# A change to a kernel

A Trainium2 kernel in Tile. Each change is traced through the code before it is run; then its result is given, and at the end why.

## The inputs

The reference program's inputs, by name, type and shape:

~~~text
L0_attn_x: float32 [2, 2048, 256]
L0_attn_Wq: float32 [3, 256, 256]
L0_attn_bq: float32 [3, 256]
L0_attn_Wk: float32 [3, 256, 256]
L0_attn_bk: float32 [3, 256]
L0_attn_Wv: float32 [3, 256, 256]
L0_attn_bv: float32 [3, 256]
L0_attn_Wo: float32 [3, 256, 256]
L0_attn_bo: float32 [3, 256]
L0_attn_omega: float32 [3, 16, 8]
L0_attn_ln1_g: float32 [3, 256]
L0_attn_ln1_b: float32 [3, 256]
L0_attn_ln2_g: float32 [3, 256]
L0_attn_ln2_b: float32 [3, 256]
L0_attn_W1: float32 [3, 256, 1024]
L0_attn_bf1: float32 [3, 1024]
L0_attn_W2: float32 [3, 1024, 256]
L0_attn_bf2: float32 [3, 256]
L0_ffn_wqkv: float32 [2, 256, 1536]
L0_ffn_q_scale: float32 [2, 64]
L0_ffn_k_scale: float32 [2, 64]
L0_ffn_wo: float32 [2, 512, 256]
L0_ffn_ln_g: float32 [2, 256]
L0_ffn_ln_b: float32 [2, 256]
L0_ffn_w1: float32 [2, 256, 1364]
L0_ffn_b1: float32 [2, 1364]
L0_ffn_w2: float32 [2, 682, 256]
L0_ffn_b2: float32 [2, 256]
L0_c: float32 [2, 256]
L0_wmod: float32 [256, 1536]
~~~

## The kernel

This version passes the check below. Parts that the changes do not touch are left out, as marked.

~~~python
from contextlib import ExitStack
import concourse.bass as bass
import concourse.tile as tile
from concourse import mybir
from concourse._compat import with_exitstack
F32 = mybir.dt.float32
AF = mybir.ActivationFunctionType
ALU = mybir.AluOpType
AX = mybir.AxisListType
PSUM = bass.MemoryType.PSUM
P = 128
KT = 2
TB = 512
NCH = TB // P
TA = 256
NCA = TA // P
EPS = 1e-5
C_ID, C_CAUS, C_MEAN, C_NH, C_HM, C_HM2, C_WIN, C_END = 0, 128, 256, 384, 512, 520, 536, 792
V_C = 0
V_A = 4
VA = {"bq": 0, "bk": 2, "bo": 4, "g1": 6, "b1": 8, "g2": 10, "b2": 12, "bf1": 14, "bf2": 22}
VA_N = 24
V_F = V_A + 3 * VA_N
VF = {"lg": 0, "lb": 2, "b1a": 4, "b1g": 10, "b2": 16}
VF_N = 18
V_END = V_F + 2 * VF_N
HID_CH = [128] * 5 + [42]
@with_exitstack
def block_kernel(ctx: ExitStack, tc: tile.TileContext, t: dict, out: bass.AP):
    nc = tc.nc
    x_in = t["x"]
    B, S, D = x_in.shape
    NB = S // TB
    LA = t["Wq"].shape[0]
    DFF = t["W1"].shape[2]
    NF = DFF // P
    LF = t["wqkv"].shape[0]
    INNER = t["wo"].shape[1]
    HID = t["w2"].shape[1]
    NH = 8
    const = ctx.enter_context(tc.tile_pool(name="const", bufs=1))
    xdram = ctx.enter_context(tc.tile_pool(name="xdram", bufs=1, space=bass.MemoryType.DRAM))
    vec = const.tile([P, V_END], F32, name="vec")
    nc.sync.dma_start(vec, t["vecs"])
    cst = const.tile([P, C_END], F32, name="cst")
    nc.sync.dma_start(cst, t["consts"])
    ident = cst[:, C_ID : C_ID + P]
# ... lines 48 to 53 left out
    eps_t = const.tile([P, 1], F32, name="eps_t")
    nc.gpsimd.memset(eps_t, EPS)
    eps_d = const.tile([P, 1], F32, name="eps_d")
    nc.gpsimd.memset(eps_d, 16e-6)
    mhalf = const.tile([P, 16], F32, name="mhalf")
    nc.gpsimd.memset(mhalf, -0.5)
    mod = const.tile([P, 6, KT, B], F32, name="mod")
    omt = const.tile([P, LA, 2, 4, 2, 8], F32, name="omt")
    bvb = const.tile([P, LA, D], F32, name="bvb")
# ... lines 63 to 66 left out
    NROW = R_G0 + 4 * B
    nc.scalar.preload_act_table_set("natural_log_exp_and_others")
    done = set()
    def planned(jobs, at_once):
        jobs, live, held, now, count = iter(jobs), [], {}, 0.0, 0
        while True:
            while len(live) < at_once:
# ... lines 74 to 77 left out
                count += 1
            if not live:
                return
            e = min(
                e[:2] + [e] for e in live
                if held.get(e[3], e) is e and (e[4] is None or e[4] in done)
            )[2]
            if e[3]:
                held[e[3]] = e
            step = next(e[2], None)
            keep = step[2] if step and len(step) > 2 else None
            for k in [k for k, o in held.items() if o is e and k != keep]:
                del held[k]
            if step is None:
                live.remove(e)
                continue
            now = max(now, e[0]) + step[0]
            e[0] = now + step[1]
            e[3:] = list(step[2:]) + [None] * (4 - len(step))
    def woven(chains):
        chains, live, newest = iter(chains), [], None
        coming = next(chains, None)
        while coming or live:
            if coming and (newest is None or newest not in live or newest[1] >= coming[1]):
                newest = [coming[0], 0]
                live.append(newest)
                coming = next(chains, None)
            for e in list(live):
                e[1] += 1
                if next(e[0], live) is live:
                    live.remove(e)
    def parked(name, shape):
        return {
            (b, n): xdram.tile(shape, F32, tag=f"{name}{b}{n}", name=f"{name}{b}{n}")
            for b in range(B)
            for n in range(NB)
        }
    xmid = parked("x", [P, NCH, D])
    hmid = parked("h", [P, KT, TB])
    shared = ctx.enter_context(tc.tile_pool(name="wAF", bufs=1))
    ROOM = 3072
    nt = S // P
    NFH = len(HID_CH)
    def load_attn(l):
        wqkv = shared.tile([P, ROOM], F32, tag="wa0", name="wqkv").rearrange("p (k n) -> p k n", k=KT)
        nc.sync.dma_start(wqkv, t["wqkv"][l].rearrange("(k p) n -> p k n", p=P))
        room = shared.tile([P, ROOM], F32, tag="wb0", name="rsn_wo")
        rsn = room[:, : nt * P].rearrange("p (t i d) -> p t i d", i=2, d=64)
        nc.scalar.dma_start(rsn, t["rope_s"])
        room2 = shared.tile([P, ROOM], F32, tag="wa1", name="rc_qks")
# ... lines 128 to 135 left out
    def scale_tables(rc, rsn, qks):
        for hf in range(2):
            nc.gpsimd.tensor_tensor(
                rsn[:, :, :, 32 * hf : 32 * hf + 32],
                rsn[:, :, :, 32 * hf : 32 * hf + 32],
                qks[:, :, 32 * (1 - hf) : 32 * (1 - hf) + 32].unsqueeze(1).to_broadcast([P, nt, 2, 32]),
                ALU.mult,
            )
        nc.vector.tensor_tensor(rc, rc, qks.unsqueeze(1).to_broadcast([P, nt, 2, 64]), ALU.mult)
    AW, GW = HID_CH[0] * (NFH - 1), HID_CH[-1]
    G_AT = 64
    def load_mlp(l):
        W1W = 2 * AW + G_AT + GW
        w1 = shared.tile([P, ROOM], F32, tag="wb1", name="w1")[:, : KT * W1W].rearrange(
            "p (k n) -> p k n", k=KT
        )
        src = t["w1"][l].rearrange("(k p) n -> p k n", p=P)
        nc.gpsimd.memset(w1[:, :, 2 * AW + GW : 2 * AW + G_AT], 0.0)
        for dst, at, w in (
            (0, 0, AW), (AW, HID, AW), (2 * AW, AW, GW), (2 * AW + G_AT, HID + AW, GW)
        ):
            nc.sync.dma_start(w1[:, :, dst : dst + w], src[:, :, at : at + w])
        return w1
    def load_w2(pool, l):
        w2 = pool.tile([P, NFH, D], F32, tag="w2", name="w2")
        nc.scalar.dma_start(
            w2[:, : NFH - 1, :], t["w2"][l, :AW, :].rearrange("(k p) n -> p k n", p=P)
        )
        nc.scalar.dma_start(w2[:GW, NFH - 1, :], t["w2"][l, AW:, :])
        return w2
    attn_w, mlp_w = {}, {}
    with ExitStack() as c1:
        wp = c1.enter_context(tc.tile_pool(name="wA", bufs=1))
        psum = c1.enter_context(tc.tile_pool(name="psA", bufs=1, space=PSUM))
        brow = wp.tile([P, NROW, D], F32, name="brow")
        hp = c1.enter_context(tc.tile_pool(name="hA", bufs=3))
        work = c1.enter_context(tc.tile_pool(name="workA", bufs=2))
        def load_x(b, n):
            xin = work.tile([P, NCA, D], F32, tag="xin", name="xin", bufs=3)
            nc.sync.dma_start(
                xin, x_in[b, n * TA : (n + 1) * TA, :].rearrange("(c p) d -> p c d", p=P)
            )
            return xin
        def mm_tile(name):
            return psum.tile([P, TB], F32, tag="mm", name=name, bufs=3)
        with tc.tile_pool(name="pro", bufs=1) as pro:
            wmod = pro.tile([P, KT, 6 * D], F32, name="wmod")
# ... lines 183 to 185 left out
            om_rep = pro.tile([P, LA, 8], F32, name="om_rep")
            for h in range(8):
                nc.gpsimd.dma_start(om_rep[16 * h : 16 * h + 16], t["omega"].rearrange("l d m -> d l m"))
            W = {}
            for l in range(LA):
                pool = shared if l < 2 else wp
                wa = pool.tile([P, ROOM], F32, tag=f"wa{l}", name=f"wa{l}")
                wb = pool.tile([P, ROOM], F32, tag=f"wb{l}", name=f"wb{l}")
# ... lines 194 to 207 left out
            sg = pro.tile([P, KT * B], F32, name="sg")
# ... lines 209 to 212 left out
            cols = pro.tile([P, NROW, KT], F32, name="cols")
            def col(i, *parts):
                op = parts[2] if len(parts) > 2 else ALU.add
                if len(parts) == 1:
                    nc.vector.tensor_copy(cols[:, i, :], parts[0])
                else:
                    nc.vector.tensor_tensor(cols[:, i, :], parts[0], parts[1], op)
            def va(l, name):
                o = V_A + l * VA_N + VA[name]
                return vec[:, o : o + KT]
            def spread(lo, hi):
                for i in range(lo, hi, 2):
                    wide = pro.tile([P, 2 * KT, P], F32, tag="wide", name="wide", bufs=2)
# ... lines 226 to 242 left out
            pm = mm_tile("pm")
# ... lines 244 to 255 left out
            for i in (2, 5):
                sgn = pro.tile([P, KT, B], F32, name=f"sgn{i}")
                nc.vector.tensor_scalar(sgn, mod[:, i], 0.0, 2.0, ALU.is_ge, ALU.mult)
                nc.vector.tensor_scalar(sgn, sgn, -1.0, None, ALU.add)
                neg = pro.tile([P, KT, B], F32, name=f"neg{i}")
# ... lines 261 to 287 left out
        rp = c1.enter_context(tc.tile_pool(name="rA", bufs=2))
        fp = c1.enter_context(tc.tile_pool(name="featA", bufs=2))
        sp = c1.enter_context(tc.tile_pool(name="smallA", bufs=2))
        def normed(src):
            mv = sp.tile([P, NCA, 2], F32, tag="mv", name="mv")
            for c in range(NCA):
                bs = sp.tile([P, 6], F32, tag="bs", name="bs")
                nc.vector.bn_stats(bs, src[:, c, :])
                nc.vector.bn_aggr(mv[:, c, :], bs)
            rs = sp.tile([P, NCA], F32, tag="rs", name="rs")
            nc.scalar.activation(rs, mv[:, :, 1], AF.Ln, bias=eps_t)
            nc.scalar.activation(rs, rs, AF.Exp, scale=-0.5)
            dn = work.tile([P, NCA, D], F32, tag="dn", name="dn", bufs=3)
# ... lines 301 to 304 left out
            return dn
        def turned(dn, dst, gain, bias):
            tp = mm_tile("ntp").rearrange("p (k c) -> p k c", k=KT)
            for kt in range(KT):
                for c in range(NCA):
                    nc.tensor.transpose(
                        tp[:, kt, c * P : (c + 1) * P], dn[:, c, kt * P : (kt + 1) * P], ident
                    )
            for kt in range(KT):
                nc.scalar.activation(dst[:, kt, :], tp[:, kt, :], AF.Identity, bias=bias(kt), scale=gain(kt))
        def scaled(dn, gi, bi, plus=None):
            r = work.tile([P, NCA, D], F32, tag="res", name="res", bufs=6)
            add = brow[:, bi, :].unsqueeze(1).to_broadcast([P, NCA, D])
            if plus is not None:
                nc.gpsimd.tensor_tensor(plus, plus, add, ALU.add)
                add = plus
            nc.gpsimd.tensor_tensor(r, dn, brow[:, gi, :].unsqueeze(1).to_broadcast([P, NCA, D]), ALU.mult)
            nc.gpsimd.tensor_tensor(r, r, add, ALU.add)
            return r
        state = {}
        zsum = {}
        zero = rp.tile([P, 1], F32, tag="zero", name="zero", bufs=1)
        nc.gpsimd.memset(zero, 0.0)
        par = rp.tile([P, 2], F32, tag="par", name="par", bufs=1)
        nc.vector.tensor_reduce(par, hmask.rearrange("p (i q) -> p q i", q=2), AX.X, ALU.add)
        vpads = [
            rp.tile([P, NCA, 8, 4, 16], F32, tag=f"vp{i}", name=f"vp{i}", bufs=1) for i in range(2)
# ... lines 332 to 335 left out
        def favor_layer(b, n, l, h, hres):
            va = V_A + l * VA_N
            def v(name, i=0):
                return vec[:, va + VA[name] + i : va + VA[name] + i + 1]
            xs = {}
            for wn, bn in (("Wq", "bq"), ("Wk", "bk")):
                pq = mm_tile("pq").rearrange("p (g c) -> p g c", g=KT)
# ... lines 343 to 351 left out
                xs[wn] = fp.tile([P, 2, KT, TA], F32, tag="xs", name="xs", bufs=2)
# ... lines 353 to 378 left out
            for wn in ("Wq", "Wk"):
# ... lines 380 to 391 left out
                ft = fp.tile([P, KT, TA], F32, tag=f"f{wn}", name="ft", bufs=1)
# ... lines 393 to 395 left out
            qe = sp.tile([P, KT, 2, TA], F32, tag="qe", name="qe", bufs=1)
# ... lines 397 to 399 left out
            z = fp.tile([P, KT, TA], F32, tag="z", name="z", bufs=1)
# ... lines 401 to 410 left out
            zsum[b, l] = sp.tile([P, KT], F32, tag=f"z{b}{l}", name="zl")
# ... lines 412 to 417 left out
            ktm = fp.tile([P, NCA, KT, P], F32, tag="ktm", name="ktm", bufs=1)
            nc.scalar.copy(ktm, tk)
            def scores(c):
                cs = slice(c * P, (c + 1) * P)
                scs = [psum.tile([P, KT, 2, P], F32, tag="sc", name="sc", bufs=4) for _ in range(4)]
# ... lines 423 to 429 left out
                for i in range(4):
                    am = sp.tile([P, 2 * KT, P], F32, tag="att", name="att", bufs=8)
# ... lines 432 to 450 left out
            sm = sp.tile([P, NCA, KT, P], F32, tag="sum", name="sum", bufs=1)
# ... lines 452 to 460 left out
            else:
                half = sp.tile([P, KT, P], F32, tag="stm", name="sth")
# ... lines 463 to 469 left out
            rb = fp.tile([P, KT, TA], F32, tag="rb", name="rb", bufs=1)
# ... lines 471 to 473 left out
            nd = mm_tile("nd").rearrange("p (g c) -> p g c", g=KT)
            def from_states(c, first):
                for g in range(KT):
                    nc.tensor.matmul(
                        nd[:, g, c * P : (c + 1) * P],
                        states[c][:, g, :],
                        qf[:, g, c * P : (c + 1) * P],
                        start=first and g == 0,
                        stop=False,
                        skip_group_check=True,
                    )
            def from_values(c, first):
                for g in range(KT):
                    for q in range(2):
# ... lines 488 to 506 left out
            if old is None:
                state[b, l] = sp.tile([P, KT, P], F32, tag=f"st{b}{l}", name="st", bufs=1)
            nc.gpsimd.tensor_tensor(state[b, l], states[1], sm[:, 1], ALU.add)
            aT = fp.tile([P, KT, TA], F32, tag="aT", name="aT", bufs=1)
            nc.vector.tensor_tensor(aT, nd, rb, ALU.mult)
            yield 3.0, 1.2
            s = work.tile([P, NCA, D], F32, tag="s", name="s1")
            po = mm_tile("po").rearrange("p (c d) -> p c d", c=NCA)
# ... lines 515 to 527 left out
            h1 = hp.tile([P, KT, TA], F32, tag="h1", name="h1", bufs=3)
# ... lines 529 to 531 left out
            acc = psum.tile([P, NCA, D], F32, tag="acc", name="acc", bufs=1)
            fr = {}
            for f in range(NF + 1):
                if f < NF:
                    pf = psum.tile([P, TA], F32, tag="sc", name="pf", bufs=4)
# ... lines 537 to 544 left out
                    fr[f] = fp.tile([P, TA], F32, tag="fr", name="fr", bufs=3)
# ... lines 546 to 558 left out
            s = work.tile([P, NCA, D], F32, tag="s", name="s2")
# ... lines 560 to 565 left out
            h2 = hp.tile([P, KT, TA], F32, tag="h", name="h2")
# ... lines 567 to 570 left out
        def next_weights():
            late.append(0)
            if len(late) == B:
                attn_w[0] = load_attn(0)
                mlp_w[0] = load_mlp(0)
            elif len(late) == 2 * B:
                scale_tables(*attn_w[0][1:4])
        late = []
        def favor_block(b, n):
            dn = normed(early.pop(b) if n == 0 else load_x(b, n))
            yield 0.0, 4.0
            h = hp.tile([P, KT, TA], F32, tag="h", name="h0")
# ... lines 583 to 591 left out
            x1 = scaled(h, R_GE + b, R_BE + b, load_x(b, n))
            at = n * NCA % NCH
            blk = b, n * TA // TB
            nc.sync.dma_start(xmid[blk][:, at : at + NCA, :], x1)
            dn = normed(x1)
            yield 0.0, 7.0
            hm = hp.tile([P, KT, TA], F32, tag="hm", name="hm", bufs=1)
            turned(dn, hm, lambda k: mod[:, 4, k, b : b + 1], lambda k: mod[:, 3, k, b : b + 1])
            nc.sync.dma_start(hmid[blk][:, :, at * P : at * P + TA], hm)
            yield 0.5, 0.0
        with tc.manual_schedule(engines={mybir.EngineType.PE}):
            planned([favor_block(b, n) for n in range(S // TA) for b in range(B)], 4)
    with ExitStack() as c2:
        strm = c2.enter_context(tc.tile_pool(name="strm", bufs=2 * B * NB))
        wp = c2.enter_context(tc.tile_pool(name="wF", bufs=1))
        work = c2.enter_context(tc.tile_pool(name="workF", bufs=8))
        ap_ = c2.enter_context(tc.tile_pool(name="attF", bufs=2))
        psum = c2.enter_context(tc.tile_pool(name="psF", bufs=1, space=PSUM))
        def mm2(name):
            return psum.tile([P, TB], F32, tag="mm", name=name, bufs=2)
        def new_stream(b, n, before):
            s = strm.tile([P, 2 * TB + 1], F32, tag="s", name=f"s_{b}_{n}")
            if before is None:
                nc.gpsimd.memset(s[:, TB : TB + 1], 0.0)
            else:
                nc.gpsimd.tensor_copy(s[:, TB : TB + 1], before[:, 2 * TB : 2 * TB + 1])
            return s
        def rows(s):
            return [s[:, :TB], s[:, TB + 1 :]]
        entry = {}
        for b in range(B):
            for n in range(NB):
                s = new_stream(b, n, entry.get((b, n - 1)))
                for kt in range(KT):
                    nc.sync.dma_start(rows(s)[kt], hmid[b, n][:, kt, :])
                entry[b, n] = s
        win_r = wp.tile([P, 2 * P], F32, name="win_r")
        for i in range(2):
            nc.gpsimd.tensor_copy(win_r[:, i * P : (i + 1) * P], win[:, (1 - i) * P : (2 - i) * P])
        w2s = {0: load_w2(wp, 0)}
        streams = [entry, {}]
        mids = [{}, {}]
        keys, vals = {}, {}
        def v(l, name, i=0, rows_=P):
            o = V_F + l * VF_N + VF[name] + i
            return vec[:rows_, o : o + 1]
        def attn_tile(l, b, n, c):
            cur, mid = streams[l], mids[l]
            wqkv, rc, rsn, _, wo = attn_w[l]
            if l > 0 and (b, n, c) == (0, 1, 0):
                mlp_w[l] = load_mlp(l)
                w2s[l] = load_w2(wp, l)
            s = cur[b, n]
            ti = n * NCH + c
            qk = work.tile([P, 2, NH, 64], F32, tag="w4", name="qk")
            vt = ap_.tile([P, INNER], F32, tag="v", name="vt", bufs=5)
            def project(i):
                pq = mm2("pqkv")
                for kt in range(KT):
                    nc.tensor.matmul(
                        pq,
                        s[:, kt * TB + c * P : kt * TB + (c + 1) * P],
                        wqkv[:, kt, i * INNER : (i + 1) * INNER],
                        start=(kt == 0),
                        stop=(kt == KT - 1),
                    )
                nc.scalar.copy(vt if i == 2 else qk[:, i].rearrange("p h d -> p (h d)"), pq)
            project(0)
            yield
            project(1)
            rot = work.tile([P, 2, NH, 64], F32, tag="w4", name="rot")
            for hf in range(2):
                lo, hi = 32 * hf, 32 * (1 - hf)
                nc.gpsimd.tensor_tensor(
                    rot[:, :, :, lo : lo + 32],
                    qk[:, :, :, hi : hi + 32],
                    rsn[:, ti, :, lo : lo + 32].unsqueeze(2).to_broadcast([P, 2, NH, 32]),
                    ALU.mult,
                )
            sq = work.tile([P, 2 * NH, 64], F32, tag="w4", name="sq")
            nc.scalar.activation(sq, qk.rearrange("p i h d -> p (i h) d"), AF.Square)
            ss = ap_.tile([P, 2 * NH], F32, tag="ss", name="ss")
            nc.vector.tensor_reduce(ss, sq, AX.X, ALU.add)
            nc.vector.tensor_scalar(ss, ss, 1e-24, None, ALU.max)
            nc.gpsimd.tensor_tensor(ss, ss, mhalf, ALU.pow)
            yield
            project(2)
            nc.vector.tensor_tensor(
                qk, qk, rc[:, ti].unsqueeze(2).to_broadcast([P, 2, NH, 64]), ALU.mult
            )
            nc.gpsimd.tensor_tensor(qk, qk, rot, ALU.add)
            yield
            qk3 = qk.rearrange("p i h d -> p (i h) d")
            nc.vector.tensor_tensor(qk3, qk3, ss.unsqueeze(2).to_broadcast([P, 2 * NH, 64]), ALU.mult)
            yield
            yield
            if ti == 0:
                keys[l, b] = ap_.tile([P, NH // 2, 4, P], F32, tag="kT", name="kT", bufs=1)
            kT = keys[l, b]
            qT = ap_.tile([P, NH // 2, P], F32, tag="qT", name="qT")
            for i in range(2):
                tp = psum.tile([P, NH // 2, P], F32, tag="tr", name="tp", bufs=3)
                flat = qk[:, i].rearrange("p h d -> p (h d)")
                for pr in range(NH // 2):
                    nc.tensor.transpose(tp[:, pr, :], flat[:, pr * P : (pr + 1) * P], ident)
                if i == 0:
                    nc.scalar.copy(qT, tp)
                else:
                    nc.vector.tensor_copy(kT[:, :, ti % 4, :], tp)
            vals[l, b, ti] = vt
            nj = 1 if ti == 0 else 2
            kw = nj * P
            at = ti % 4
            if nj == 1:
                around, slots, wm = [ti], slice(0, 1), win[:, P:]
            elif at == 0:
                around, slots, wm = [ti, ti - 1], slice(0, 4, 3), win_r
            else:
                around, slots, wm = [ti - 1, ti], slice(at - 1, at + 1), win
            yield
            if l > 0 and (b, ti) == (0, 0):
                nc.scalar.preload_act_table_set("natural_log_exp_and_others")
            mx = ap_.tile([P, NH], F32, tag="mx", name="mx")
            sm = ap_.tile([P, NH], F32, tag="sum", name="sum")
            probs = []
            for hg in range(2):
                pm = work.tile([P, 4, kw], F32, tag="w4", name="pm")
                probs.append(pm)
                sp_ = psum.tile([P, 2, TB], F32, tag="sim", name="sim", bufs=1)
                for pp in range(2):
                    pr = 2 * hg + pp
                    for par in range(2):
                        rs_ = slice(64 * par, 64 * par + 64)
                        nc.tensor.matmul(
                            sp_[:, par, pp * 256 : pp * 256 + kw],
                            qT[rs_, pr, :],
                            kT[rs_, pr, slots, :],
                            start=True,
                            stop=True,
                        )
                for pp in range(2):
                    for par in range(2):
                        hd = 4 * hg + 2 * pp + par
                        nc.vector.tensor_tensor_reduce(
                            pm[:, hd - 4 * hg, :],
                            sp_[:, par, pp * 256 : pp * 256 + kw],
                            wm,
                            1.0,
                            -3e38,
                            ALU.add,
                            ALU.max,
                            mx[:, hd : hd + 1],
                        )
                h4 = slice(4 * hg, 4 * hg + 4)
                nc.vector.tensor_scalar(mx[:, h4], mx[:, h4], -1.0, None, ALU.mult)
                for hd in range(4 * hg, 4 * hg + 4):
                    nc.scalar.activation(
                        pm[:, hd - 4 * hg, :],
                        pm[:, hd - 4 * hg, :],
                        AF.Exp,
                        bias=mx[:, hd : hd + 1],
                        accum_out=sm[:, hd : hd + 1],
                    )
                yield
            def turned(pr):
                tp = psum.tile([P, 2, nj, P], F32, tag="tr", name="ptp", bufs=3)
                for u in range(2):
                    for j in range(nj):
                        nc.tensor.transpose(
                            tp[:, u, j, :],
                            probs[pr // 2][:, 2 * (pr % 2) + u, j * P : (j + 1) * P],
                            ident,
                        )
                pT = ap_.tile([P, 2, nj, P], F32, tag="pT", name="pT", bufs=4)
                if pr % 2:
                    nc.vector.tensor_copy(pT, tp)
                else:
                    nc.scalar.copy(pT, tp)
                return pT
            av = psum.tile([P, NH // 2, P], F32, tag="av", name="av", bufs=1)
            def weigh(pr, pT):
                for j in range(nj):
                    for u in range(2):
                        hd = 2 * pr + u
                        nc.tensor.matmul(
                            av[64 * u : 64 * u + 64, pr, :],
                            vals[l, b, around[j]][:, hd * 64 : (hd + 1) * 64],
                            pT[:, u, j, :],
                            start=(j == 0),
                            stop=(j == nj - 1),
                            skip_group_check=True,
                        )
            pT = [turned(0), turned(1)]
            yield
            for pr in range(2):
                weigh(pr, pT[pr])
            pT = [turned(2), turned(3)]
            nc.vector.reciprocal(sm, sm)
            rr = ap_.tile([P, NH, 64], F32, tag="rr", name="rr", bufs=1)
            nc.gpsimd.tensor_copy(rr, sm.unsqueeze(2).to_broadcast([P, NH, 64]))
            yield
            for pr in range(2, 4):
                weigh(pr, pT[pr - 2])
            rt = psum.tile([P, NH // 2, P], F32, tag="tr", name="rt", bufs=3)
            for k in range(NH // 2):
                nc.tensor.transpose(
                    rt[:, k, :], rr[:, 2 * k : 2 * k + 2, :].rearrange("p h d -> p (h d)"), ident
                )
            rb = ap_.tile([P, NH // 2, P], F32, tag="rb", name="rb", bufs=1)
            nc.scalar.copy(rb, rt)
            oT = ap_.tile([P, NH // 2, P], F32, tag="oT", name="oT")
            nc.vector.tensor_tensor(oT, av, rb, ALU.mult)
            yield
            yield
            po = mm2("po2")[:, : KT * P].rearrange("p (m c) -> p m c", m=KT)
            for m in range(KT):
                for k in range(INNER // P):
                    nc.tensor.matmul(
                        po[:, m, :],
                        wo[:, k, m * P : (m + 1) * P],
                        oT[:, k, :],
                        start=(k == 0),
                        stop=(k == INNER // P - 1),
                    )
            if c == 0:
                mid[b, n] = new_stream(b, n, mid.get((b, n - 1)))
            y = mid[b, n]
            cs = slice(c * P, (c + 1) * P)
            for m in range(KT):
                nc.vector.tensor_tensor(rows(y)[m][:, cs], po[:, m, :], rows(s)[m][:, cs], ALU.add)
            yield
            src = y[:, : 2 * TB].rearrange("p (k c) -> p k c", k=KT)[:, :, cs]
            def mean_of(a, name):
                both = ap_.tile([P, P], F32, tag="both", name="both")
                nc.gpsimd.tensor_tensor(both, a[:, 0, :], a[:, 1, :], ALU.add)
                m = mm2(name)[:, :P]
                nc.tensor.matmul(m, mean_w, both, start=True, stop=True)
                return m
            mean = mean_of(src, "mean")
            yield
            d = ap_.tile([P, KT, P], F32, tag="ln_d", name="ln_d")
            nc.vector.tensor_tensor(d, src, mean.unsqueeze(1).to_broadcast([P, KT, P]), ALU.subtract)
            sq2 = ap_.tile([P, KT, P], F32, tag="ln_sq", name="ln_sq")
            nc.scalar.activation(sq2, d, AF.Square)
            yield
            var = mean_of(sq2, "var")
            yield
            rs = ap_.tile([P, P], F32, tag="rs", name="ln_rs")
            nc.scalar.activation(rs, var, AF.Ln, bias=eps_t)
            nc.scalar.activation(rs, rs, AF.Exp, scale=-0.5)
            nc.vector.tensor_tensor(d, d, rs.unsqueeze(1).to_broadcast([P, KT, P]), ALU.mult)
            for kt in range(KT):
                nc.scalar.activation(
                    s[:, kt * TB + c * P : kt * TB + (c + 1) * P],
                    d[:, kt, :],
                    AF.Identity,
                    bias=v(l, "lb", kt),
                    scale=v(l, "lg", kt),
                )
        def finish_block(l, b, n, acc):
            y = mids[l][b, n]
            last = l == LF - 1
            if not last:
                nxt = streams[l + 1]
                z = new_stream(b, n, nxt.get((b, n - 1)))
                zr = rows(z)
                nxt[b, n] = z
            else:
                z = work.tile([P, KT, TB], F32, tag="w4", name="z")
                zr = [z[:, 0, :], z[:, 1, :]]
            for m in range(KT):
                nc.vector.scalar_tensor_tensor(
                    zr[m], acc[:, m, :], v(l, "b2", m), rows(y)[m], ALU.add, ALU.add
                )
            if last:
                xt = work.tile([P, NCH, D], F32, tag="w4", name="xl")
                nc.sync.dma_start(xt, xmid[b, n])
                for m in range(KT):
                    nc.scalar.activation(zr[m], zr[m], AF.Identity, scale=mod[:, 5, m, b : b + 1])
                return zr, xt
        def write_block(b, n, zr, xt):
            res = work.tile([P, NCH, D], F32, tag="w4", name="res")
            for c2_ in range(NCH // 2):
                tp = psum.tile([P, 2, D], F32, tag="tr", name="ztp", bufs=3)
                for u in range(2):
                    c = 2 * c2_ + u
                    for m in range(KT):
                        nc.tensor.transpose(
                            tp[:, u, m * P : (m + 1) * P], zr[m][:, c * P : (c + 1) * P], ident
                        )
                half = slice(2 * c2_, 2 * c2_ + 2)
                nc.vector.tensor_tensor(res[:, half, :], tp, xt[:, half, :], ALU.add)
            nc.sync.dma_start(
                out[b, n * TB : (n + 1) * TB, :].rearrange("(c p) d -> p c d", p=P), res
            )
        def mlp(l):
            w1, w2 = mlp_w[l], w2s[l]
            tiles = [(b, n, f) for b in range(B) for n in range(NB) for f in range(NFH)]
            ge, ready = {}, None
            for i, (b, n, f) in enumerate(tiles):
                if l + 1 < LF and i == NFH:
                    attn_w[l + 1] = load_attn(l + 1)
                if l + 1 < LF and i == 3 * NFH:
                    scale_tables(*attn_w[l + 1][1:4])
                hb, w = streams[l][b, n], HID_CH[f]
                pg = psum.tile([P, TB], F32, tag="tr", name="pg", bufs=3)
                if f < NFH - 1:
                    pa = mm2("pa")
                    parts = ((pg, AW + f * P, P), (pa, f * P, P))
                    gate = pg
                else:
                    pa = pg
                    parts = ((pg, 2 * AW, G_AT + GW),)
                    gate = pg[G_AT : G_AT + w, :]
                for pt, off, m in parts:
                    for kt in range(KT):
                        nc.tensor.matmul(
                            pt[:m, :],
                            w1[:, kt, off : off + m],
                            hb[:, kt * TB : (kt + 1) * TB],
                            start=(kt == 0),
                            stop=(kt == KT - 1),
                        )
                ge[i] = ap_.tile([P, TB], F32, tag="pT", name="ge", bufs=4)
                nc.scalar.activation(ge[i][:w, :], gate, AF.Gelu, bias=v(l, "b1g", f, w))
                nc.vector.scalar_tensor_tensor(
                    ge[i][:w, :], pa[:w, :], v(l, "b1a", f, w), ge[i][:w, :], ALU.add, ALU.mult
                )
                if ready:
                    write_block(*ready)
                    ready = None
                if i > 0:
                    ready = second(l, i - 1, tiles[i - 1], ge.pop(i - 1), w2)
                yield
            ready = second(l, len(tiles) - 1, tiles[-1], ge.pop(len(tiles) - 1), w2)
            if ready:
                yield
                write_block(*ready)
        accs = [None]
        def second(l, i, tile_, g, w2):
            b, n, f = tile_
            w = HID_CH[f]
            if f == 0:
                accs[0] = psum.tile([P, KT, TB], F32, tag="sim", name="acc", bufs=1)
            acc = accs[0]
            for m in range(KT):
                nc.tensor.matmul(
                    acc[:, m, :],
                    w2[:w, f, m * P : (m + 1) * P],
                    g[:w, :],
                    start=(f == 0),
                    stop=(f == NFH - 1),
                )
            if f == NFH - 1:
                done = finish_block(l, b, n, acc)
                return done and (b, n, *done)
        chains = []
        for l in range(LF):
            for b in range(B):
                for n in range(NB):
                    for c in range(NCH):
                        first = l > 0 and (b, n, c) == (0, 0, 0)
                        chains.append((attn_tile(l, b, n, c), 46 if first else 4))
            chains.append((mlp(l), 11))
        woven(chains)
_PLAIN = {
# ... lines 958 to 998 left out
    scale = np.power(base[None, :], power[:, None])
    scale = np.concatenate([scale, scale], -1)
# ... lines 1001 to 1003 left out
        qk = np.stack([v * scale * f(8.0), v / scale], 1).astype(f)
# ... lines 1005 to 1009 left out
    def put(col, a, width=P):
        for k in range(0, len(a), width):
            part = a[k : k + width]
            v[: len(part), col + k // width] = part
    c = inp["L0_c"]
    for kt in range(KT):
# ... lines 1016 to 1022 left out
        for n, src in names.items():
# ... lines 1024 to 1034 left out
def kernel(**inputs):
# ... lines 1036 to 1044 left out
    args = {
        k: nc.dram_tensor(f"in_{k}_dram", a.shape, mybir.dt.from_np(a.dtype), kind="ExternalInput").ap()
# ... lines 1047 to 1049 left out
    out = nc.dram_tensor("out_0_dram", shape, F32, kind="ExternalOutput").ap()
# ... lines 1051 to 1055 left out
~~~

## The check

Each version is built for the chip and then run in the instruction-level simulator with its race detector on. The run must end, and the outputs must be finite and agree with the reference within bounds. A version can fail by a data race, a semaphore race, a deadlock, NaN or inf, wrong values, a read of memory that it has not written, or a refusal by the build. The simulator fills memory that was never written with NaN and refuses most reads of bytes that still belong to an earlier tile. Tile gives a tile its slot at its first write; tiles of one tag take their slots in the order in which the code first writes them, while other ready work may be reordered; a deadlock over slots is found when the kernel is built.

## Change 1, to the kernel above

~~~diff
--- before.py
+++ after.py
@@ -94,18 +94,8 @@
             now = max(now, e[0]) + step[0]
             e[0] = now + step[1]
             e[3:] = list(step[2:]) + [None] * (4 - len(step))
-    def woven(chains):
-        chains, live, newest = iter(chains), [], None
-        coming = next(chains, None)
-        while coming or live:
-            if coming and (newest is None or newest not in live or newest[1] >= coming[1]):
-                newest = [coming[0], 0]
-                live.append(newest)
-                coming = next(chains, None)
-            for e in list(live):
-                e[1] += 1
-                if next(e[0], live) is live:
-                    live.remove(e)
+    STEPS = [0.0, 0.09, 0.22, 1.07, 1.12, 1.22, 2.11, 2.21, 3.04, 3.08, 3.10, 3.28]
+    FEED = 0.33
     def parked(name, shape):
         return {
             (b, n): xdram.tile(shape, F32, tag=f"{name}{b}{n}", name=f"{name}{b}{n}")
@@ -607,17 +597,17 @@
         work = c2.enter_context(tc.tile_pool(name="workF", bufs=8))
         ap_ = c2.enter_context(tc.tile_pool(name="attF", bufs=2))
         psum = c2.enter_context(tc.tile_pool(name="psF", bufs=1, space=PSUM))
-        def mm2(name):
-            return psum.tile([P, TB], F32, tag="mm", name=name, bufs=2)
+        def bank(name):
+            return psum.tile([P, TB], F32, tag="ps", name=name, bufs=8)
         def new_stream(b, n, before):
-            s = strm.tile([P, 2 * TB + 1], F32, tag="s", name=f"s_{b}_{n}")
+            s = strm.tile([P, 2 * TB + 2], F32, tag="s", name=f"s_{b}_{n}")
             if before is None:
                 nc.gpsimd.memset(s[:, TB : TB + 1], 0.0)
             else:
                 nc.gpsimd.tensor_copy(s[:, TB : TB + 1], before[:, 2 * TB : 2 * TB + 1])
             return s
         def rows(s):
-            return [s[:, :TB], s[:, TB + 1 :]]
+            return [s[:, :TB], s[:, TB + 1 : 2 * TB + 1]]
         entry = {}
         for b in range(B):
             for n in range(NB):
@@ -631,7 +621,8 @@
         w2s = {0: load_w2(wp, 0)}
         streams = [entry, {}]
         mids = [{}, {}]
-        keys, vals = {}, {}
+        vals = {}
+        kT = ap_.tile([P, NH // 2, 4, P], F32, name="kT", bufs=1)
         def v(l, name, i=0, rows_=P):
             o = V_F + l * VF_N + VF[name] + i
             return vec[:rows_, o : o + 1]
@@ -644,9 +635,9 @@
             s = cur[b, n]
             ti = n * NCH + c
             qk = work.tile([P, 2, NH, 64], F32, tag="w4", name="qk")
-            vt = ap_.tile([P, INNER], F32, tag="v", name="vt", bufs=5)
+            vt = ap_.tile([P, INNER], F32, tag="v", name="vt", bufs=6)
             def project(i):
-                pq = mm2("pqkv")
+                pq = bank("pqkv")
                 for kt in range(KT):
                     nc.tensor.matmul(
                         pq,
@@ -670,27 +661,24 @@
                 )
             sq = work.tile([P, 2 * NH, 64], F32, tag="w4", name="sq")
             nc.scalar.activation(sq, qk.rearrange("p i h d -> p (i h) d"), AF.Square)
-            ss = ap_.tile([P, 2 * NH], F32, tag="ss", name="ss")
+            ss = ap_.tile([P, 2 * NH], F32, tag="ss", name="ss", bufs=3)
             nc.vector.tensor_reduce(ss, sq, AX.X, ALU.add)
             nc.vector.tensor_scalar(ss, ss, 1e-24, None, ALU.max)
-            nc.gpsimd.tensor_tensor(ss, ss, mhalf, ALU.pow)
+            nc.scalar.activation(ss, ss, AF.Ln)
+            nc.scalar.activation(ss, ss, AF.Exp, scale=-0.5)
             yield
             project(2)
             nc.vector.tensor_tensor(
                 qk, qk, rc[:, ti].unsqueeze(2).to_broadcast([P, 2, NH, 64]), ALU.mult
             )
             nc.gpsimd.tensor_tensor(qk, qk, rot, ALU.add)
+            nc.vector.tensor_tensor(
+                qk[:, 1], qk[:, 1], ss[:, NH:].unsqueeze(2).to_broadcast([P, NH, 64]), ALU.mult
+            )
             yield
-            qk3 = qk.rearrange("p i h d -> p (i h) d")
-            nc.vector.tensor_tensor(qk3, qk3, ss.unsqueeze(2).to_broadcast([P, 2 * NH, 64]), ALU.mult)
-            yield
-            yield
-            if ti == 0:
-                keys[l, b] = ap_.tile([P, NH // 2, 4, P], F32, tag="kT", name="kT", bufs=1)
-            kT = keys[l, b]
             qT = ap_.tile([P, NH // 2, P], F32, tag="qT", name="qT")
             for i in range(2):
-                tp = psum.tile([P, NH // 2, P], F32, tag="tr", name="tp", bufs=3)
+                tp = bank("tp").rearrange("p (k c) -> p k c", c=P)
                 flat = qk[:, i].rearrange("p h d -> p (h d)")
                 for pr in range(NH // 2):
                     nc.tensor.transpose(tp[:, pr, :], flat[:, pr * P : (pr + 1) * P], ident)
@@ -717,13 +705,13 @@
             for hg in range(2):
                 pm = work.tile([P, 4, kw], F32, tag="w4", name="pm")
                 probs.append(pm)
-                sp_ = psum.tile([P, 2, TB], F32, tag="sim", name="sim", bufs=1)
+                sp_ = [bank("sim") for _ in range(2)]
                 for pp in range(2):
                     pr = 2 * hg + pp
                     for par in range(2):
                         rs_ = slice(64 * par, 64 * par + 64)
                         nc.tensor.matmul(
-                            sp_[:, par, pp * 256 : pp * 256 + kw],
+                            sp_[par][:, pp * 256 : pp * 256 + kw],
                             qT[rs_, pr, :],
                             kT[rs_, pr, slots, :],
                             start=True,
@@ -734,7 +722,7 @@
                         hd = 4 * hg + 2 * pp + par
                         nc.vector.tensor_tensor_reduce(
                             pm[:, hd - 4 * hg, :],
-                            sp_[:, par, pp * 256 : pp * 256 + kw],
+                            sp_[par][:, pp * 256 : pp * 256 + kw],
                             wm,
                             1.0,
                             -3e38,
@@ -743,18 +731,25 @@
                             mx[:, hd : hd + 1],
                         )
                 h4 = slice(4 * hg, 4 * hg + 4)
-                nc.vector.tensor_scalar(mx[:, h4], mx[:, h4], -1.0, None, ALU.mult)
+                nc.vector.scalar_tensor_tensor(
+                    mx[:, h4], mx[:, h4], -1.0, ss[:, h4], ALU.mult, ALU.mult
+                )
                 for hd in range(4 * hg, 4 * hg + 4):
                     nc.scalar.activation(
                         pm[:, hd - 4 * hg, :],
                         pm[:, hd - 4 * hg, :],
                         AF.Exp,
                         bias=mx[:, hd : hd + 1],
+                        scale=ss[:, hd : hd + 1],
                         accum_out=sm[:, hd : hd + 1],
                     )
+                nc.vector.reciprocal(sm[:, h4], sm[:, h4])
+                nc.gpsimd.tensor_tensor(
+                    pm, pm, sm[:, h4].unsqueeze(2).to_broadcast([P, 4, kw]), ALU.mult
+                )
                 yield
             def turned(pr):
-                tp = psum.tile([P, 2, nj, P], F32, tag="tr", name="ptp", bufs=3)
+                tp = bank("ptp")[:, : 2 * nj * P].rearrange("p (u j c) -> p u j c", u=2, j=nj)
                 for u in range(2):
                     for j in range(nj):
                         nc.tensor.transpose(
@@ -768,8 +763,7 @@
                 else:
                     nc.scalar.copy(pT, tp)
                 return pT
-            av = psum.tile([P, NH // 2, P], F32, tag="av", name="av", bufs=1)
-            def weigh(pr, pT):
+            def weigh(av, pr, pT):
                 for j in range(nj):
                     for u in range(2):
                         hd = 2 * pr + u
@@ -781,29 +775,17 @@
                             stop=(j == nj - 1),
                             skip_group_check=True,
                         )
-            pT = [turned(0), turned(1)]
+            pT = []
+            for hg in range(2):
+                pT += [turned(2 * hg), turned(2 * hg + 1)]
+                yield
+            av = bank("av").rearrange("p (k c) -> p k c", c=P)
+            for pr in range(NH // 2):
+                weigh(av, pr, pT[pr])
+            oT = ap_.tile([P, NH // 2, P], F32, tag="oT", name="oT")
+            nc.vector.tensor_copy(oT, av)
             yield
-            for pr in range(2):
-                weigh(pr, pT[pr])
-            pT = [turned(2), turned(3)]
-            nc.vector.reciprocal(sm, sm)
-            rr = ap_.tile([P, NH, 64], F32, tag="rr", name="rr", bufs=1)
-            nc.gpsimd.tensor_copy(rr, sm.unsqueeze(2).to_broadcast([P, NH, 64]))
-            yield
-            for pr in range(2, 4):
-                weigh(pr, pT[pr - 2])
-            rt = psum.tile([P, NH // 2, P], F32, tag="tr", name="rt", bufs=3)
-            for k in range(NH // 2):
-                nc.tensor.transpose(
-                    rt[:, k, :], rr[:, 2 * k : 2 * k + 2, :].rearrange("p h d -> p (h d)"), ident
-                )
-            rb = ap_.tile([P, NH // 2, P], F32, tag="rb", name="rb", bufs=1)
-            nc.scalar.copy(rb, rt)
-            oT = ap_.tile([P, NH // 2, P], F32, tag="oT", name="oT")
-            nc.vector.tensor_tensor(oT, av, rb, ALU.mult)
-            yield
-            yield
-            po = mm2("po2")[:, : KT * P].rearrange("p (m c) -> p m c", m=KT)
+            po = bank("po2")[:, : KT * P].rearrange("p (m c) -> p m c", m=KT)
             for m in range(KT):
                 for k in range(INNER // P):
                     nc.tensor.matmul(
@@ -817,37 +799,34 @@
                 mid[b, n] = new_stream(b, n, mid.get((b, n - 1)))
             y = mid[b, n]
             cs = slice(c * P, (c + 1) * P)
-            for m in range(KT):
-                nc.vector.tensor_tensor(rows(y)[m][:, cs], po[:, m, :], rows(s)[m][:, cs], ALU.add)
-            yield
-            src = y[:, : 2 * TB].rearrange("p (k c) -> p k c", k=KT)[:, :, cs]
+            plain = [a.rearrange("p (k c) -> p k c", k=KT)[:, :, cs] for a in (y, s)]
+            nc.vector.tensor_tensor(plain[0], po, plain[1], ALU.add)
+            src, normed_ = [
+                a[:, : 2 * TB].rearrange("p (k c) -> p k c", k=KT)[:, :, cs] for a in (y, s)
+            ]
             def mean_of(a, name):
                 both = ap_.tile([P, P], F32, tag="both", name="both")
                 nc.gpsimd.tensor_tensor(both, a[:, 0, :], a[:, 1, :], ALU.add)
-                m = mm2(name)[:, :P]
+                yield
+                m = bank(name)[:, :P]
                 nc.tensor.matmul(m, mean_w, both, start=True, stop=True)
                 return m
-            mean = mean_of(src, "mean")
-            yield
+            mean = yield from mean_of(src, "mean")
             d = ap_.tile([P, KT, P], F32, tag="ln_d", name="ln_d")
             nc.vector.tensor_tensor(d, src, mean.unsqueeze(1).to_broadcast([P, KT, P]), ALU.subtract)
             sq2 = ap_.tile([P, KT, P], F32, tag="ln_sq", name="ln_sq")
             nc.scalar.activation(sq2, d, AF.Square)
-            yield
-            var = mean_of(sq2, "var")
-            yield
+            var = yield from mean_of(sq2, "var")
             rs = ap_.tile([P, P], F32, tag="rs", name="ln_rs")
             nc.scalar.activation(rs, var, AF.Ln, bias=eps_t)
             nc.scalar.activation(rs, rs, AF.Exp, scale=-0.5)
-            nc.vector.tensor_tensor(d, d, rs.unsqueeze(1).to_broadcast([P, KT, P]), ALU.mult)
-            for kt in range(KT):
-                nc.scalar.activation(
-                    s[:, kt * TB + c * P : kt * TB + (c + 1) * P],
-                    d[:, kt, :],
-                    AF.Identity,
-                    bias=v(l, "lb", kt),
-                    scale=v(l, "lg", kt),
-                )
+            nc.vector.tensor_tensor(normed_, d, rs.unsqueeze(1).to_broadcast([P, KT, P]), ALU.mult)
+            if c == NCH - 1:
+                for kt in range(KT):
+                    h = s[:, kt * TB : (kt + 1) * TB]
+                    nc.scalar.activation(
+                        h, h, AF.Identity, bias=v(l, "lb", kt), scale=v(l, "lg", kt)
+                    )
         def finish_block(l, b, n, acc):
             y = mids[l][b, n]
             last = l == LF - 1
@@ -861,7 +840,7 @@
                 zr = [z[:, 0, :], z[:, 1, :]]
             for m in range(KT):
                 nc.vector.scalar_tensor_tensor(
-                    zr[m], acc[:, m, :], v(l, "b2", m), rows(y)[m], ALU.add, ALU.add
+                    zr[m], acc[m], v(l, "b2", m), rows(y)[m], ALU.add, ALU.add
                 )
             if last:
                 xt = work.tile([P, NCH, D], F32, tag="w4", name="xl")
@@ -872,7 +851,7 @@
         def write_block(b, n, zr, xt):
             res = work.tile([P, NCH, D], F32, tag="w4", name="res")
             for c2_ in range(NCH // 2):
-                tp = psum.tile([P, 2, D], F32, tag="tr", name="ztp", bufs=3)
+                tp = bank("ztp").rearrange("p (u d) -> p u d", u=2)
                 for u in range(2):
                     c = 2 * c2_ + u
                     for m in range(KT):
@@ -894,9 +873,9 @@
                 if l + 1 < LF and i == 3 * NFH:
                     scale_tables(*attn_w[l + 1][1:4])
                 hb, w = streams[l][b, n], HID_CH[f]
-                pg = psum.tile([P, TB], F32, tag="tr", name="pg", bufs=3)
+                pg = bank("pg")
                 if f < NFH - 1:
-                    pa = mm2("pa")
+                    pa = bank("pa")
                     parts = ((pg, AW + f * P, P), (pa, f * P, P))
                     gate = pg
                 else:
@@ -932,11 +911,11 @@
             b, n, f = tile_
             w = HID_CH[f]
             if f == 0:
-                accs[0] = psum.tile([P, KT, TB], F32, tag="sim", name="acc", bufs=1)
+                accs[0] = [bank("acc") for _ in range(KT)]
             acc = accs[0]
             for m in range(KT):
                 nc.tensor.matmul(
-                    acc[:, m, :],
+                    acc[m],
                     w2[:w, f, m * P : (m + 1) * P],
                     g[:w, :],
                     start=(f == 0),
@@ -945,15 +924,20 @@
             if f == NFH - 1:
                 done = finish_block(l, b, n, acc)
                 return done and (b, n, *done)
-        chains = []
+        steps, start = [], 0.0
+        NT, NM = B * nt, B * NB * NFH
         for l in range(LF):
-            for b in range(B):
-                for n in range(NB):
-                    for c in range(NCH):
-                        first = l > 0 and (b, n, c) == (0, 0, 0)
-                        chains.append((attn_tile(l, b, n, c), 46 if first else 4))
-            chains.append((mlp(l), 11))
-        woven(chains)
+            tiles = [attn_tile(l, b, n, c) for b in range(B) for n in range(NB) for c in range(NCH)]
+            steps += [(start + i + at, l, i, g) for i, g in enumerate(tiles) for at in STEPS]
+            at, g = start + NT, mlp(l)
+            ramps = [0.5, 1.3, 1.8, 2.2, 2.6, 3.0]
+            whens = [at + w for w in ramps]
+            whens += [whens[-1] + FEED * (i + 1) for i in range(NM - len(ramps))]
+            steps += [(w, l, NT, g) for w in whens] + [(whens[-1] + FEED, l, NT, g)]
+            start = whens[-1] - 1.0
+        with tc.manual_schedule(engines={mybir.EngineType.PE}):
+            for *_, g in sorted(steps, key=lambda e: e[:3]):
+                next(g, None)
 _PLAIN = {
     "x": "L0_attn_x",
     "Wq": "L0_attn_Wq",
~~~

### Trace

**Step 1. Hunks in order.**
- `woven` goes; `STEPS` (12 times) and `FEED = 0.33` come.
- `mm2` becomes `bank`, tag "ps", 8 buffers of one PSUM bank. Tags mm, tr, sim and av all move to it.
- Streams are one column wider (`2 * TB + 2`), and `rows` is cut to match.
- `kT` is one tile for all b and l. `vt` has 6 buffers, `ss` has 3.
- `pow` becomes Ln and Exp. Keys are scaled early; query scale moves into `scale=ss` and into `mx`.
- `sim` is two banks. Probabilities are divided by their sum on GpSimd; `rr`, `rt`, `rb` go.
- All four `turned` calls come in two segments, then all `weigh` calls in one. `oT` is a copy.
- Residual add and LayerNorm use strided views of `y` and `s`; lg/lb are applied once per block.
- `mean_of` becomes a generator. `acc` is a list of two banks.
- Sorted timed steps run under `manual_schedule(engines={PE})`.

**Step 2. Do the segments match `STEPS`?** Yields in `attn_tile`: after project(0), project(1), project(2), the qT/kT part, hg 0, hg 1, turned 0/1, turned 2/3, av, then one in each `mean_of`. That is 11 yields, 12 calls of `next`, and `STEPS` has 12 entries. The segments for tile i are: transposes i+1.07, scores 1.12 and 1.22, turned 2.11 and 2.21, weigh 3.04, po 3.08, mean 3.10, var 3.28. Every tile runs to its end.

**Step 3. Widened stream.** `a.rearrange("p (k c) -> p k c", k=KT)` on 1026 columns gives c = 513, so row 1 begins at 513 = TB+1, as `rows` says. Column 1025 is never touched, since `cs` ends at 512. `normed_` for c writes row 1 at 512+128c to 639+128c; tile c+1 reads its residual from 513+128(c+1) = 641+128c and projects from 640+128c. No overlap. The copy of `before[:, 2 * TB]` reads column 1024, beyond anything `normed_` writes. This closes.

**Step 4. Shared `kT`.** Slot ti%4 is written at i+1.07 and last read by tile i+1 at i+2.22; it is rewritten at i+5.07. At ti = 0 only slot 0 is read, just written. `vt` of tile i is read at i+3.04 and i+4.04 and six buffers last to i+6.22. `ss` spans i+0.09 to i+1.22, with three buffers.

**Step 5. Softmax arithmetic.** `mx` = -(max)·ss with ss > 0, the exponent takes `scale=ss`, and `nc.vector.tensor_scalar(ss, ss, 1e-24, None, ALU.max)` keeps Ln finite. `sm` is written by the four accumulators before `reciprocal`. GpSimd operands `pm` and `sm` are in SBUF, so the Trainium skill's PSUM page is respected. The two-input VectorE operations take at most one PSUM tensor: `po` with `s`, `acc[m]` with `y`.

**Step 6. PSUM banks.** 8 × 2 KiB fills the 16 KiB exactly, as 2+3+2+1 banks did before. Only `acc` (two banks) is held across segments by design. The two `start=True` groups in one sim bank use disjoint columns and each is a single matmul, so the cleared bits lose no partial sum.

**Step 7. Producers across layers.** The MLP's first block is read from NT+0.5; block k is normalised at 4k+6.28, the last at NT+2.28, while blocks after the first are first read from NT+3.33. Layer 1's start is `whens[-1] - 1.0`. Its last input block is finished at start+1.33 and needed no earlier than start+4, since `(0, 1, 0)` shows at least two blocks. `load_attn(1)` comes at NT+3.33, after the last `wo` use at NT+2.08. These names exist when used.

**Step 8. Tag "w4", 8 buffers.** At about i+1.12: qk, rot, sq of i+1, pm1 of i-1, pm0 of i; pm1 of i follows at 1.22. Six or so live, so there is room.

**Step 9. Tag "pT", 4 buffers.** Two kinds of tile share it: `pT = ap_.tile([P, 2, nj, P], F32, tag="pT", name="pT", bufs=4)` and `ge[i] = ap_.tile([P, TB], F32, tag="pT", name="ge", bufs=4)`. In mid-attention, tile i takes two at 2.11 and two at 2.21, all four released by the `weigh` loop at 3.04, before tile i+1 takes more at 3.11. That is exactly four, with none spare. What happens once the MLP starts inside the attention tail?

Merged order near NT:
- 0.11, 0.21: tile NT-2 takes four.
- 0.5: MLP step 0, `ge[0]`.
- 1.04: tile NT-2 weighs, releases four.
- 1.11, 1.21: tile NT-1 takes four.
- 1.3: MLP step 1, `ge[1]`, then `second(0)`.
- 1.8: MLP step 2, `ge[2]`, then `second(1)`.
- 2.04: tile NT-1 weighs.

**Step 10. `ge[0]`.** It finds the four held by tile NT-2. Its writer is ScalarE, so TensorE passes on to the weigh at 1.04 (pg and pa hold two banks, av takes a third). A slot frees and `ge[0]` gets it. Tile NT-1 then gets three slots; its fourth pT waits for `ge[0]`, which `second(0)` at 1.3 releases. TensorE reaches it: the ptp bank, pg, pa and acc make five banks. No cycle yet.

**Step 11. `ge[1]`.** In code order the fourth pT of tile NT-1 (1.21) is first written before `ge[1]` (1.3), so it takes the slot of `ge[0]`. Now the four slots are pT 0 to 3 of tile NT-1. All are read only by `for pr in range(NH // 2): weigh(av, pr, pT[pr])` at 2.04. `ge[1]` needs one of them. The `second(1)` matmul at 1.8 has `g[:w, :]` = `ge[1]` as moving operand, and precedes that weigh on TensorE, whose order `manual_schedule(engines={mybir.EngineType.PE})` pins to the code's. So: `ge[1]` waits for weigh of NT-1, which stands behind `second(1)`, which waits for `ge[1]`. A closed cycle.

**Step 12. Could anything open it?** Reordering on ScalarE or VectorE does not free a slot, since only TensorE reads release pT. Tiles of one tag are first written in code order, so `ge[1]` cannot go ahead of the fourth pT. B and S do not enter: the times are relative to NT. The partly omitted functions do not touch this tag's pool, which opens in the second section. The old code kept no pinned TensorE order here, and weighed pT pairs separately.

**Step 13. Weighing.** Data paths, arithmetic, views and bank totals closed. The slot cycle on tag "pT" at the first attention-to-MLP hand-over of layer 0 is present on every schedule and would be met when the kernel is built. The forecast is a deadlock.

Verdict before the run: it deadlocks (chance of passing: 6 in 100).

### Result

The version deadlocked.

~~~text
DeadlockException: Deadlock detected!
Tile rsn_wo_18853 (needed by I-18854, InstDMACopy from kernel.py::116) is waiting for a slot of tag 'wb0' of pool 'wAF' (bufs=1); all of that tag's slots are held by rsn_wo_13293.
Tile w1_19701 (needed by I-19702, InstMemset from kernel.py::143) is waiting for a slot of tag 'wb1' of pool 'wAF' (bufs=1); all of that tag's slots are held by w1_13300.
Tile w2_19707 (needed by I-19708, InstDMACopy from kernel.py::151) is waiting for a slot of tag 'w2' (without tag= or offset=, a tile's tag is its name) of pool 'wF' (bufs=1); all of that tag's slots are held by w2_13950.
Tile s_0_0_18871 (needed by I-18872, InstMemset from kernel.py::605) is waiting for a slot of tag 's' of pool 'strm' (bufs=16); all of that tag's slots are held by s_0_0_13915, s_0_0_14198, s_0_1_13919, s_0_1_14806, s_0_2_13923, s_0_2_15414, s_0_3_13927, s_0_3_16022, s_1_0_13931, s_1_0_16614, s_1_1_13935, s_1_1_17222, s_1_2_13939, s_1_2_17830, s_1_3_13943, s_1_3_18438.
Tile ge_18756 (needed by I-18757, InstActivation from kernel.py::895) is waiting for a slot of tag 'pT' of pool 'attF' (bufs=4); all of that tag's slots are held by pT_18721, pT_18728, pT_18735, pT_18742.
If the tiles on a line above must be live at the same time, raise bufs= for their tag or give some of them another tag.
  line 1035, in kernel: with tile.TileContext(nc) as tc:
~~~

## Trying a fix

Step 11 found it: `ge_18756` is the waiting `ge[1]`, and `pT_18721` to `pT_18742` fill tag 'pT' (bufs=4). A fifth buffer is needed. Separately, layer 1's `mlp` needs 50 `next` calls: 48 tiles, last `second`, last `write_block`. `steps` gives 49.

~~~diff
--- before.py
+++ after.py
@@ -758,5 +758,5 @@
                             ident,
                         )
-                pT = ap_.tile([P, 2, nj, P], F32, tag="pT", name="pT", bufs=4)
+                pT = ap_.tile([P, 2, nj, P], F32, tag="pT", name="pT", bufs=5)
                 if pr % 2:
                     nc.vector.tensor_copy(pT, tp)
@@ -892,5 +892,5 @@
                             stop=(kt == KT - 1),
                         )
-                ge[i] = ap_.tile([P, TB], F32, tag="pT", name="ge", bufs=4)
+                ge[i] = ap_.tile([P, TB], F32, tag="pT", name="ge", bufs=5)
                 nc.scalar.activation(ge[i][:w, :], gate, AF.Gelu, bias=v(l, "b1g", f, w))
                 nc.vector.scalar_tensor_tensor(
@@ -934,5 +934,5 @@
             whens = [at + w for w in ramps]
             whens += [whens[-1] + FEED * (i + 1) for i in range(NM - len(ramps))]
-            steps += [(w, l, NT, g) for w in whens] + [(whens[-1] + FEED, l, NT, g)]
+            steps += [(w, l, NT, g) for w in whens + [whens[-1] + FEED, whens[-1] + 2 * FEED]]
             start = whens[-1] - 1.0
         with tc.manual_schedule(engines={mybir.EngineType.PE}):
~~~

With five slots `ge[1]` takes the one that `second(0)` frees, and `ge[2]` the one of `second(1)`; neither needs the last weigh. The extra `next` reaches the last `write_block` and is harmless on a finished generator. The fifth buffer costs 2 KiB per partition; `rr` and `rb` gave back 4 KiB and the sixth `vt` took 2, so space should hold to within 64 bytes. Bank waits or an unseen numeric slip remain possible. Chance of passing: 80 in 100.

The patched version passed the check.

The run confirms that five slots open the cycle and that the build gets through; it was not run on a chip. The patch cures the fault for the check and keeps the timed steps. `ge` and `pT` still share one tag, so the MLP's tiles can still wait for attention's, and each partition gives up 2 KiB. A fifth buffer was enough, but it is not the only way out: by the code, a tag of its own for `ge` would also end that wait. The added `next` call was not tested alone, so the need for it rests on the count of yields.

## Why change 1 failed

Tiles of one tag take slots in the order in which the code writes them, and a pinned TensorE reads in the traced order. So a reader of a waiting tile must not stand ahead of the reads that free its slot. The rule comes from the message and the stated slot order.

The shared tag also stands in the first kernel. There `chains.append((mlp(l), 11))` started the MLP only after the last attention tile's eleventh segment, which holds its final `weigh`.

The second rule: `next(g, None)` runs a generator only as often as it is scheduled, and what follows the last reached yield is silently left out. The old `woven` called each generator until it ended.

On a chip. The build stops while the instructions are being ordered, so no program exists and nothing reaches a chip.

The trace in hindsight. The forecast was right. Step 11 decided it, and steps 9 and 10 supplied the slots and times. The message names no waiting tile of tag 'ps', which agrees with step 10's finding that the banks suffice at the hand-over.

One omission: step 2 counted calls for `attn_tile` only. In the last layer `mlp` yields NM times and once more before its final `write_block`, so it needs NM+2 calls, while `whens` plus one entry gave NM+1. By the code, the last output block would never have been written. No run showed this second fault: the first build stopped before it, and the patched version already had the extra call.

To carry over. When a change pins TensorE to the traced order and retimes two interleaved chains that share a slot tag, walk the hand-over between them. Check that no reader of a waiting tile stands ahead of the reads that release its slot, and count each generator's yields against its scheduled calls.
